# A change to a kernel

A Trainium2 kernel in raw Bass. Each change is traced through the code before it is run; then its result is given, and at the end why.

## The inputs

The reference program's inputs, by name, type and shape:

~~~text
L0_attn_a_x: float32 [4, 1024, 128]
L0_attn_a_Wk: float32 [128, 128]
L0_attn_a_Wq: float32 [128, 128]
L0_attn_a_Wv: float32 [128, 128]
L0_attn_a_Wo: float32 [128, 128]
L0_attn_a_bo: float32 [128]
L0_attn_a_kln_w: float32 [8]
L0_attn_a_kln_b: float32 [8]
L0_attn_a_qln_w: float32 [8]
L0_attn_a_qln_b: float32 [8]
L0_attn_b_ternary_factor_u: float32 [1024, 128]
L0_attn_b_ternary_factor_v: float32 [1024, 128]
L0_ffn_ln1_g: float32 [128]
L0_ffn_ln1_b: float32 [128]
L0_ffn_attn_w: float32 [128, 128]
L0_ffn_ln2_g: float32 [128]
L0_ffn_ln2_b: float32 [128]
L0_ffn_gate_w: float32 [8, 128]
L0_ffn_gate_proj: float32 [8, 512, 128]
L0_ffn_up_proj: float32 [8, 512, 128]
L0_ffn_down_proj: float32 [8, 128, 512]
~~~

## The kernel

This version passes the check below. Parts that the changes do not touch are left out, as marked.

~~~python
from contextlib import ExitStack
import concourse.bass as bass
from concourse import mybir
F32 = mybir.dt.float32
F32R = mybir.dt.float32r
BF16 = mybir.dt.bfloat16
U32 = mybir.dt.uint32
I32 = mybir.dt.int32
ALU = mybir.AluOpType
ACT = mybir.ActivationFunctionType
AX = mybir.AxisListType
P = 128
BATCH, SEQ, DIM = 4, 1024, 128
TILES = SEQ // P
ALL = BATCH * TILES
HALF = 512
# ... lines 17 to 22 left out
CH, RANK = 16, 64
MSG_SCALE = 0.03125
EXPERTS, INTER = 8, 512
# ... lines 26 to 28 left out
TOP = 2
UNROLL = 8
HALVES = 2
FULL_NB = TOP * ALL // HALVES - (EXPERTS - 1)
# ... lines 33 to 46 stand in the diff
    def __init__(self, eng, sem, base=0):
        self.eng, self.sem, self.base, self.n = eng, sem, base, 0
# ... lines 49 to 52 left out
def row_moments(dve, link, stats, mean, spread, work, tiles, spread_twice=None):
# ... lines 54 to 56 left out
    link(dve.scalar_tensor_tensor(out=work, in0=work, scalar=0.25, in1=work, op0=ALU.mult, op1=ALU.mult))
    link(dve.tensor_tensor(spread, stats[:, 0:tiles, 2], stats[:, 0:tiles, 5], ALU.add))
    link(dve.scalar_tensor_tensor(out=spread, in0=spread, scalar=1.0 / DIM, in1=work, op0=ALU.mult, op1=ALU.add))
# ... lines 60 to 71 left out
def half_deviations(act, k, a):
    _, plain, twice = half_columns(a)
    both = k["x_dev"][:, plain.start:twice.stop]
    return act.activation(both, both, ACT.Sqrt)
def half_scales(dve, link, k, a):
    mine, plain, twice = half_columns(a)
    both = slice(plain.start, twice.stop)
# ... lines 79 to 84 left out
def clear_semaphores(nc, sems, drained=True):
    with nc.Block(no_gpsimd_drain=not drained) as block:
        @block.gpsimd
        def _(pool):
            numbers = sorted(s.num for s in sems)
            while numbers:
# ... lines 91 to 93 left out
                pool.sem_clear(range(numbers[0], numbers[0] + n))
                del numbers[:n]
def setup_phase(nc, d, k):
    with ExitStack() as ctx, ExitStack() as phase:
        def sb(name, shape, dt=F32):
            return ctx.enter_context(nc.sbuf_tensor(name, shape, dt))
        sems = []
        def sem(name):
            sems.append(ctx.enter_context(nc.semaphore(name)))
            return sems[-1]
# ... lines 104 to 167 left out
        def _(pool):
# ... lines 169 to 176 left out
            pool.memset(k["ones"][:, :], 1.0).then_inc(below_ones, 1)
# ... lines 178 to 183 left out
            pool.tensor_scalar(centring[:, :], k["ones"][:, :], -1.0 / DIM, None, ALU.mult).then_inc(centring_part, 1)
# ... lines 185 to 248 left out
def attention_phase(nc, d, k):
# ... lines 250 to 252 left out
    SCORE_UNITS, MAX_UNITS = 38, 39
# ... lines 254 to 257 left out
    with ExitStack() as ctx, ExitStack() as phase:
        def sb(name, shape, dt=F32):
            return ctx.enter_context(nc.sbuf_tensor(name, shape, dt))
        sems = []
        def sem(name):
            sems.append(ctx.enter_context(nc.semaphore(name)))
            return sems[-1]
# ... lines 265 to 288 left out
        x_in, rows_clear, link_sem, var_ready, dev_ready, z_ready, stack_ready, shift_ready = (
# ... lines 290 to 332 left out
        def sequence(g, prev, prep, follows):
# ... lines 334 to 337 left out
            for i in range(SCORE_UNITS):
# ... lines 339 to 359 left out
                if follows and begin <= i <= end:
                    upto = -(-MAX_UNITS * (i - begin + 1) // (end - begin + 1))
# ... lines 362 to 791 left out
        def _(dve):
# ... lines 793 to 855 left out
            def maxima_unit(u, n):
# ... lines 857 to 859 left out
                dve.tensor_reduce(maxima[:, qt, h:h + heads, part], src, AX.X, ALU.max).then_inc(u.free(), 1)
# ... lines 861 to 870 left out
            def normalise(u, link, g, n):
# ... lines 872 to 876 left out
                dve.tensor_tensor(o_tok[:, mine, g * GROUP:(g + 1) * GROUP, :], o[:, :, :, 0:HD],
                                  o_den[:, mine, :].unsqueeze(3).broadcast_to([P, HALF_T, GROUP, HD]), ALU.mult).then_inc(u.free(), 1)
# ... lines 879 to 949 left out
            before = link.n
            for b in range(BATCH - 1):
                link, u = Link(dve, link_sem, before + b * LINKS_BATCH), Units(b, UNITS_BEFORE)
# ... lines 953 to 957 left out
            link, u = Link(dve, link_sem, before + b * LINKS_BATCH), Units(b, UNITS_BEFORE)
# ... lines 959 to 970 left out
def moe_phase(nc, d, k, name, first_time, out_dram=None, first_half=0):
# ... lines 972 to 977 left out
    FACTOR_PARTS = CH * DIM // HALF
# ... lines 979 to 986 stand in the diff
    SUM_PARTS = 2 * (GROUPS_ALL - GROUPS_BEFORE)
    SUMS_FROM, BACK_AFTER, ADDS_FROM, ADDS_PAIR = 18, HALF_NB + 12, HALF_NB + 7, 3
    with ExitStack() as ctx, ExitStack() as phase:
        def sb(n, shape, dt=F32):
            return ctx.enter_context(nc.sbuf_tensor(f"{name}_{n}", shape, dt))
        sems = []
        def sem(n):
            sems.append(ctx.enter_context(nc.semaphore(f"{name}_{n}")))
            return sems[-1]
        def pair(n):
            return [ctx.enter_context(nc.psum_tensor(f"{name}_{n}{i}", [P, HALF], F32)) for i in range(2)]
# ... lines 998 to 1002 left out
        rows = [k["rows0"], sb("rows1", [P, HALF_TILES, ROW])]
        logits, pick, other, chosen = (sb(n, [P, ALL, EXPERTS]) for n in ("logits", "pick", "other", "chosen"))
        count0, count1, place = (sb(n, [P, HALF_TILES, EXPERTS]) for n in ("count0", "count1", "place"))
        rank = sb("rank", [P, EXPERTS])
        blocks_int = sb("blocks_int", [P, EXPERTS], U32)
# ... lines 1008 to 1014 stand in the diff
        expert_of = sb("expert_of", [1, NB], I32)
        row_of32, row_of = sb("row_of32", [P, TOP, ALL]), sb("row_of", [P, TOP, ALL], U32)
# ... lines 1017 to 1021 left out
# ... lines 1022 to 1034 stand in the diff
        gate, up, out = pair("gate"), pair("up"), pair("out")
        inner_turn = out
        t_turn, y_ps = (ctx.enter_context(nc.psum_tensor(f"{name}_{n}", [P, HALF], F32)) for n in ("t_turn", "y_ps"))
        tally = [t_turn, y_ps]
# ... lines 1039 to 1041 left out
        link_sem, stats_done, var_ready, dev_ready, scale_ready = (
            sem(n) for n in ("link", "stats_done", "var_ready", "dev_ready", "scale_ready"))
# ... lines 1044 to 1046 left out
            sem(n) for n in ("y_done", "norm_ready", "turn_full", "normT_ready", "product_full", "product_free"))
# ... lines 1048 to 1053 stand in the diff
            sems.extend(scattered)
        loaded = [sem(f"loaded{i}") for i in range(UNROLL)]
        t_turned, t32_ready, goes_ready, t_hi_ready, t_lo_ready, gate_full, up_full, inner_turned, y_full, y_ready = (
            sem(n) for n in ("t_turned", "t32_ready", "goes_ready", "t_hi_ready", "t_lo_ready", "gate_full", "up_full",
                             "inner_turned", "y_full", "y_ready"))
# ... lines 1059 to 1072 left out
        block = phase.enter_context(nc.Block(no_gpsimd_drain=first_time))
# ... lines 1074 to 1093 left out
        def _(sp):
# ... lines 1095 to 1109 left out
            def load(n):
                sp.dma_start(t_rows[n % UNROLL][:, :], sent_rows[n * P:(n + 1) * P, :]).then_inc(loaded[n % UNROLL], 16)
# ... lines 1112 to 1117 left out
            def bring_back(a):
                sp.wait_ge(x_summed, SUM_PARTS)
                for i, s in enumerate(scattered):
                    sp.wait_ge(s, scattered_by((HALF_NB, NB)[a], i))
# ... lines 1122 to 1136 left out
            for n in range(UNROLL, NB):
                if n == FULL_NB:
                    sp.wait_ge(sent[1], 16 * SENT)
                sp.wait_ge(goes_ready, n - UNROLL + 1)
# ... lines 1141 to 1146 left out
            if first_time:
                sp.wait_ge(weights_kept, 16 * KEPT * len(prepared))
                for i, s in enumerate(scattered):
                    sp.wait_ge(s, scattered_by(NB, i))
# ... lines 1151 to 1164 left out
        def _(pe):
# ... lines 1166 to 1174 left out
            def head(a):
# ... lines 1176 to 1185 left out
                for i, g in enumerate(mine):
# ... lines 1187 to 1197 left out
                        mm.then_inc(product_full, 1)
                    for c in beside(a, i):
                        turn_weight(c)
            def count(a):
# ... lines 1202 to 1211 stand in the diff
                for c in range(2):
                    turn_weight(c)
            if not first_half:
                count(0)
            if first_time:
# ... lines 1217 to 1223 stand in the diff
                pe.wait_ge(factors_scaled, 1)
                for i in range(FACTOR_PARTS):
                    for j in range(HALF // DIM):
# ... lines 1227 to 1237 stand in the diff
            def products(to, w, e, i):
                cols = ds(e * INTER, INTER)
                pe.matmul(to[:, :], t_lo[i][:, :], w_hi[w][:, cols], start=True, stop=False)
                pe.matmul(to[:, :], t_hi[i][:, :], w_hi[w][:, cols], start=False, stop=False)
                return pe.matmul(to[:, :], t_hi[i][:, :], w_lo[w][:, cols], start=False, stop=True)
# ... lines 1243 to 1249 left out
                mm.then_inc(inner_turned, 1)
# ... lines 1251 to 1257 stand in the diff
                for ib in range(BLOCKS):
                    mm = pe.matmul(y_ps[:, 0:DIM], innerT[p][:, ib * P:(ib + 1) * P], w_down[:, ds(e * INTER + ib * DIM, DIM)],
# ... lines 1260 to 1268 stand in the diff
            for b in range(NB):
# ... lines 1270 to 1291 left out
        def _(act):
# ... lines 1293 to 1308 left out
            def keep_rows(a):
                act.wait_ge(second_scaled, a + 1 - first_half)
                for g in groups(a):
                    for t in range(GTOK):
                        at, mine = g * GTOK + t, g * GTOK + t - a * HALF_TILES
                        ins = act.activation(rows[a][:, mine, 0:DIM], h[:, at * DIM:(at + 1) * DIM], ACT.Identity,
                                             bias=away2[:, mine:mine + 1], scale=rstd2[:, mine:mine + 1])
                    ins.then_inc(norm_kept, 1)
# ... lines 1317 to 1323 left out
            def head(a):
                mine = groups(a)
                if a:
                    act.wait_ge(scale_ready, 1)
                for g in mine[:2]:
                    normalise(g)
                for i, g in enumerate(mine):
                    act.wait_ge(turn_full, g - GROUPS_BEFORE + 1)
                    act.activation(normT[g % 2][:, :], gate[g % 2][:, :], ACT.Identity, bias=k["ident"][:, P - 1:P],
                                   scale=k["below"][:, P - 1:P]).then_inc(normT_ready, 1)
                    if g + 2 in mine:
# ... lines 1335 to 1364 stand in the diff
                act.wait_ge(t32_ready, b + 1)
# ... lines 1366 to 1386 left out
            if first_time:
                act.wait_ge(var_ready, 4)
                act.activation(k["x_dev"][:, tiles(0)], k["x_dev"][:, tiles(0)], ACT.Sqrt).then_inc(dev_ready, 1)
        @block.gpsimd
        def _(pool):
# ... lines 1392 to 1406 left out
            def send(a, j):
                t, n = j // TOP, j % TOP
                to = k["early_rows"][:, n, t:t + 1] if first_half and not a else row_of[:, n, a * HALF_TILES + t:a * HALF_TILES + t + 1]
                pool.indirect_dma_start(sent_rows[:, :], bass.IndirectOffsetOnAxis(ap=to, axis=0),
# ... lines 1411 to 1418 stand in the diff
            else:
# ... lines 1420 to 1424 left out
            pool.wait_ge(places_ready, HALVES - first_half)
# ... lines 1426 to 1440 left out
        def _(dve):
# ... lines 1442 to 1456 left out
            def head(a):
                for i, g in enumerate(groups(a)):
# ... lines 1459 to 1469 left out
                    if i:
                        dve.wait_ge(added, PAIRS * (g - GROUPS_BEFORE))
# ... lines 1472 to 1481 stand in the diff
                row_moments(dve, link, k["stats"][:, tiles(a), :], mean2[:, :], spread2[:, :], work2[:, :], HALF_TILES).then_inc(var_ready, 1)
                values, (_, plain, twice) = logits[:, tiles(a), :], half_columns(a)
                link(dve.tensor_tensor(slope[:, :], k["x_rstd"][:, plain], k["x_dev"][:, twice], ALU.mult))
# ... lines 1485 to 1491 stand in the diff
                dve.scalar_tensor_tensor(out=away2[:, :], in0=mean2[:, :], scalar=-1.0, in1=rstd2[:, :],
                                         op0=ALU.mult, op1=ALU.mult).then_inc(second_scaled, 1)
# ... lines 1494 to 1507 stand in the diff
                                         op0=ALU.mult, op1=ALU.mult).then_inc(scale_ready, 1)
            def over_experts(column):
                return column.unsqueeze(2).broadcast_to([P, HALF_TILES, EXPERTS])
            def pick_first(dst, values, top, at):
                link(dve.tensor_reduce(top, values, AX.X, ALU.max))
# ... lines 1513 to 1517 left out
            def choose(a):
                mine = tiles(a)
                values, ours, others = logits[:, mine, :], pick[:, mine, :], other[:, mine, :]
                pick_first(ours, values, best[:, mine], rows[a][:, :, DIM + 1])
                link(dve.scalar_tensor_tensor(out=values, in0=ours, scalar=MASKED, in1=values, op0=ALU.mult, op1=ALU.add))
# ... lines 1523 to 1533 stand in the diff
                return column.unsqueeze(1).broadcast_to([P, HALF_TILES, EXPERTS])
            def scan(a):
                _, tile_counts = tallies(a)
                src, dst = count0, count1
                link(dve.tensor_copy(src[:, :, :], tile_counts))
                reach = 1
                while reach < HALF_TILES:
                    dve.tensor_copy(dst[:, 0:reach, :], src[:, 0:reach, :])
                    link(dve.tensor_tensor(dst[:, reach:, :], src[:, reach:, :], src[:, 0:HALF_TILES - reach, :], ALU.add))
                    src, dst, reach = dst, src, 2 * reach
                return src
            def blocks_of(a, counts):
                earlier_rows, tile_counts = tallies(a)
                rows_of = counts[:, HALF_TILES - 1, :]
                if a:
                    dve.scalar_tensor_tensor(out=blocks_int[:, :], in0=open_rows[:, :], scalar=-1.0, in1=rows_of, op0=ALU.add, op1=ALU.add)
                else:
                    dve.tensor_copy(blocks_int[:, :], rows_of)
                link(dve.tensor_tensor(place[:, :, :], counts[:, :, :], tile_counts, ALU.subtract))
                dve.tensor_scalar(blocks_int[:, :], blocks_int[:, :], P.bit_length() - 1, None, ALU.logical_shift_right)
                link(dve.tensor_tensor(place[:, :, :], place[:, :, :], earlier_rows, ALU.add))
                fulls, opened = parts[:, 0, :], parts[:, 1, :]
                link(dve.tensor_copy(fulls, blocks_int[:, :]))
                if not a:
                    link(dve.scalar_tensor_tensor(out=rest[:, :], in0=fulls, scalar=-float(P), in1=rows_of, op0=ALU.mult, op1=ALU.add))
                    link(dve.tensor_scalar(opened, rest[:, :], 0.0, None, ALU.is_gt))
                made = EXPERTS if a else 2 * EXPERTS
                flat_parts, *flat_reach = (w[:, :, :].rearrange("p n e -> p (n e)")[:, 0:made] for w in (parts, reach0, reach1))
                src, dst, reach = flat_parts, flat_reach[0], 1
                while reach < made:
                    dve.tensor_copy(dst[:, 0:reach], src[:, 0:reach])
                    link(dve.tensor_tensor(dst[:, reach:], src[:, reach:], src[:, 0:made - reach], ALU.add))
                    src, dst, reach = dst, flat_reach[dst is flat_reach[0]], 2 * reach
                return src
            def placed(a, upto):
                fulls = parts[:, 0, :]
                if a:
                    dve.tensor_tensor(place[:, :, :], place[:, :, :], over_tiles(open_rows[:, :]), ALU.add)
                    link(dve.scalar_tensor_tensor(out=firsts[:, 2, :], in0=upto, scalar=half_blocks[:, 0:1], in1=fulls, op0=ALU.add, op1=ALU.subtract))
                    dve.tensor_scalar(beyond[:, :, :], place[:, :, :], float(P), None, ALU.is_ge)
                    link(dve.scalar_tensor_tensor(out=jump[:, :], in0=firsts[:, 2, :], scalar=-1.0, in1=firsts[:, 1, :], op0=ALU.add, op1=ALU.subtract))
                else:
                    flat_parts = parts[:, :, :].rearrange("p n e -> p (n e)")
                    link(dve.tensor_tensor(firsts[:, 0:2, :].rearrange("p n e -> p (n e)"), upto, flat_parts, ALU.subtract))
                    dve.scalar_tensor_tensor(out=beyond[:, :, :], in0=over_tiles(fulls), scalar=float(P), in1=place[:, :, :], op0=ALU.mult, op1=ALU.is_le)
                    link(dve.tensor_tensor(jump[:, :], firsts[:, 1, :], upto[:, 0:EXPERTS], ALU.subtract))
            def rows_placed(a):
                mine = tiles(a)
                dve.scalar_tensor_tensor(out=place[:, :, :], in0=over_tiles(firsts[:, a, :]), scalar=float(P), in1=place[:, :, :], op0=ALU.mult, op1=ALU.add)
                link(dve.tensor_tensor(beyond[:, :, :], beyond[:, :, :], over_tiles(jump[:, :]), ALU.mult))
                link(dve.scalar_tensor_tensor(out=place[:, :, :], in0=beyond[:, :, :], scalar=float(P), in1=place[:, :, :], op0=ALU.mult, op1=ALU.add))
                for n, one in enumerate((pick[:, mine, :], other[:, mine, :])):
                    ins = dve.tensor_tensor(places_of[:, n, :, :], one, place[:, :, :], ALU.mult)
                link(ins)
                for n in range(TOP):
                    ins = dve.tensor_reduce(row_of32[:, n, mine], places_of[:, n, :, :], AX.X, ALU.add)
                link(ins)
                dve.tensor_copy(row_of[:, :, mine], row_of32[:, :, mine]).then_inc(places_ready, 1)
            def carry(upto):
# ... lines 1593 to 1607 stand in the diff
                dve.tensor_scalar(code_of[:, made], expert_sum[:, made], -1.0, float(EXPERTS + 1), ALU.mult, ALU.add)
                dve.tensor_scalar(expert_of[:, made], expert_sum[0:1, made], -1.0, None, ALU.add).then_inc(table_ready, 1)
            def shares():
                dve.wait_ge(table_ready, 1)
                dve.wait_ge(ratio_ready, 1)
# ... lines 1613 to 1644 stand in the diff
                if b >= 2:
                    dve.wait_ge(t_lo_ready, b - 1)
# ... lines 1647 to 1661 stand in the diff
                    dve.wait_ge(first_added, t + 1)
# ... lines 1663 to 1681 left out
            for b in range(NB):
# ... lines 1683 to 1688 left out
                    dve.wait_ge(inner_turned, b - 1)
# ... lines 1690 to 1707 stand in the diff
            for b in (NB - 2, NB - 1):
                result(b)
            if first_time:
                dve.wait_ge(token_done, HALF_TILES)
                link(stats_of(k["x"], HALF_TILES - 1))
                row_moments(dve, link, k["stats"][:, tiles(0), :], k["x_mean"][:, tiles(0)], k["x_dev"][:, tiles(0)], k["x_work"][:, :],
                            HALF_TILES).then_inc(var_ready, 1)
                dve.wait_ge(dev_ready, 4)
# ... lines 1716 to 1723 left out
        clear_semaphores(nc, sems, not first_time)
def message_phase(nc, k):
# ... lines 1726 to 1732 left out
    EARLY = ALL // HALVES
    EARLY_GROUPS = EARLY // GTOK
    COLS = GTOK * DIM
# ... lines 1736 to 1742 stand in the diff
        sems = []
        def sem(n):
            sems.append(ctx.enter_context(nc.semaphore(f"m_{n}")))
            return sems[-1]
        def ps(n, width):
            return ctx.enter_context(nc.psum_tensor(f"m_{n}", [P, width], F32))
# ... lines 1749 to 1768 left out
        ROUTE = EARLY * EXPERTS
# ... lines 1770 to 1774 left out
        at_block = flat_z[:, 3 * ROUTE:3 * ROUTE + FULL_NB * EXPERTS].rearrange("p (n e) -> p n e", e=EXPERTS)
        expert_sum = flat_z[:, 5 * ROUTE:5 * ROUTE + FULL_NB]
# ... lines 1777 to 1785 left out
        best, second, open_rows, half_blocks, firsts = (k[n] for n in ("best", "second", "open_rows", "half_blocks", "firsts"))
        f_ps = [ps(f"f_ps{s}", SEQ) for s in range(2)]
        v2_ps, v1_ps = ps("v2_ps", HALF), ps("v1_ps", HALF)
        unit = [ps(f"unit{i}", HALF) for i in range(2)]
        link_sem, var_ready, dev_ready, z_ready, z_full, zT_high, zT_ready = (
            sem(n) for n in ("link", "var_ready", "dev_ready", "z_ready", "z_full", "zT_high", "zT_ready"))
# ... lines 1792 to 1805 left out
        chosen_ready, counts_full, counts_taken, places_ready = (
            sem(n) for n in ("chosen_ready", "counts_full", "counts_taken", "places_ready"))
        landed = [sem(f"landed{i}") for i in range(2)]
        scattered = k["scattered", "f1"]
        sems.extend(scattered)
# ... lines 1811 to 1848 left out
        def _(sp):
            for to, of in ((slice(0, RANK), slice(RANK, P)), (slice(RANK, P), slice(0, RANK))):
                sp.dma_start(swapped_uv[to, :], k["uv"][of, :]).then_inc(factors_swapped, 16)
# ... lines 1852 to 1866 left out
            for i, s in enumerate(scattered):
                sp.wait_ge(s, scattered_by(NB, i))
# ... lines 1869 to 1884 left out
        def _(pe):
# ... lines 1886 to 1893 left out
            def factors(m, p, b, c):
# ... lines 1895 to 1897 left out
                for i in range(2):
# ... lines 1899 to 1903 left out
                    pe.matmul(unit[i][:, :], w_hi[p][:, :], zT_lo[:, cols], start=False, stop=True).then_inc(uv_full, 1)
# ... lines 1905 to 1910 left out
            def head_products(n, i):
                pe.wait_ge(msg_added, 2 * (n - 2) + 2)
                pe.wait_ge(head_normT_ready, i + 1)
                for j in range(STEPS[i][1] - STEPS[i][0]):
                    mm = pe.matmul(unit[1][:, j * HEAD_COLS:(j + 1) * HEAD_COLS], head_normT[:, j * P:(j + 1) * P], k["head_w"][:, :],
                                   start=True, stop=True)
                mm.then_inc(head_product, 1)
            def count(n):
                pe.wait_ge(msg_added, 2 * (n - 2) + 2)
# ... lines 1920 to 1927 stand in the diff
                    for a in range(2):
                        rows = slice(a * RANK, (a + 1) * RANK)
                        to, part = unit[a][:, t * RANK:(t + 1) * RANK], tile_of(uv32[rows, :], t)
                        if t:
                            mm = pe.transpose(to, part, k["ident"][rows, rows])
# ... lines 1933 to 1969 left out
            def message(n, taken, count):
# ... lines 1971 to 1973 left out
                for i in range(2):
                    pe.wait_ge(taken, count + i)
# ... lines 1976 to 1994 left out
            def body(b, c, n, p):
# ... lines 1996 to 2008 left out
                if sent_at(b, c, COUNT_AT):
                    pe.wait_ge(counts_taken, 1)
# ... lines 2011 to 2041 left out
        def _(act):
            def deviation(i):
                mine = slice(i * LATE, (i + 1) * LATE)
                act.wait_ge(var_ready, i)
                act.activation(dev[:, mine], spread[:, mine], ACT.Sqrt).then_inc(dev_ready, 1)
            def high_z(b):
                for i in range(2):
                    act.wait_ge(z_full, 2 * b + i + 1)
                    act.copy(permuted(zT_hi[:, :], i), natural(unit[i][:, :])).then_inc(zT_high, 1)
# ... lines 2051 to 2094 left out
            def keep_rows(i):
                act.wait_ge(early_summed, i // 2 + 1)
                act.wait_ge(second_scaled, 1)
                for t in range(2 * i, 2 * i + 2):
                    ins = act.activation(rows0[:, t, 0:DIM], rows0[:, t, 0:DIM], ACT.Identity, bias=away2[:, t:t + 1], scale=rstd2[:, t:t + 1])
                ins.then_inc(rows_kept, 1)
# ... lines 2101 to 2147 left out
                pool.tensor_tensor(passed[:, 0:1], k["ones"][:, 0:1], k["ones"][:, 0:1], ALU.add)
                for i, src in enumerate(sides):
                    ins = pool.tensor_tensor(fin_hi[:, i, :], src, k["ones"][:, :], ALU.mult)
                ins.then_inc(fin_high, 1)
                pool.wait_ge(fin_high, n + 1)
                pool.tensor_tensor(passed[:, 1:2], k["ones"][:, 0:1], k["ones"][:, 0:1], ALU.add)
# ... lines 2154 to 2193 left out
        def _(dve):
            flat_stats = k["stats"][:, :, :].rearrange("p t s -> p (t s)")
            link = Link(dve, link_sem)
            def moments(i):
                mine = slice(i * LATE, (i + 1) * LATE)
                row_moments(dve, link, k["stats"][:, mine, :], mean[:, mine], spread[:, mine], work[:, mine], LATE).then_inc(var_ready, 1)
            def scale(i):
                mine = slice(i * LATE, (i + 1) * LATE)
                dve.wait_ge(dev_ready, i)
# ... lines 2203 to 2267 left out
            def add_to_x(b):
                for i in range(2):
                    dve.wait_ge(msg_full, 2 * b + i + 1)
                    x4 = k["x"][:, b * TILES * DIM + i * HALF:b * TILES * DIM + (i + 1) * HALF]
                    dve.tensor_tensor(x4, x4, unit[i][:, :], ALU.add).then_inc(x_added, 1)
# ... lines 2273 to 2322 left out
                dve.tensor_tensor(chosen, pick, other, ALU.add).then_inc(chosen_ready, 1)
# ... lines 2324 to 2331 stand in the diff
                while reach < EARLY:
# ... lines 2333 to 2346 left out
            def route_firsts():
# ... lines 2348 to 2354 left out
                upto, fulls, opened = src, parts[:, 0, :], parts[:, 1, :]
# ... lines 2356 to 2372 left out
            def early_table():
                bounds = [P, FULL_NB, EXPERTS]
                numbers = k["numbers"][:, 0:FULL_NB].unsqueeze(2).broadcast_to(bounds)
                link(dve.tensor_tensor(at_block, numbers, firsts[:, 0, :].unsqueeze(1).broadcast_to(bounds), ALU.is_ge))
                link(dve.tensor_reduce(expert_sum, at_block, AX.X, ALU.add))
                dve.tensor_scalar(k["early_code"][:, :], expert_sum, -1.0, float(EXPERTS + 1), ALU.mult, ALU.add)
                dve.tensor_scalar(k["early_expert"][:, :], expert_sum[0:1, :], -1.0, None, ALU.add)
# ... lines 2380 to 2457 left out
def hybrid_kernel(nc, d, out):
# ... lines 2459 to 2461 left out
    k = {"back_rows": nc.dram_tensor("back_rows", (DUMP + RING * TOP * P, DIM), F32, kind="Internal").ap()}
    k["weights"] = [nc.dram_tensor(f"weights_{n}", (P, UNITS * P), F32 if n == "down" else F32R, kind="Internal").ap()
                    for n in ("gate_hi", "up_hi", "gate_lo", "up_lo", "down")]
    for name in ("f1", "f2"):
        k["sent_rows", name] = nc.dram_tensor(f"{name}_sent_rows", (NB * P, ROW), F32, kind="Internal").ap()
# ... lines 2467 to 2473 stand in the diff
                            "head_w": ([P, HEAD_COLS], F32), "gate_bias": ([P, EXPERTS], F32),
                            "x_mean": ([P, ALL], F32), "x_away": ([P, ALL], F32), "x_work": ([P, ALL // HALVES], F32),
                            "x_dev": ([P, 2 * ALL], F32), "x_rstd": ([P, 2 * ALL], F32),
                            "below": ([P, P], F32), "ones": ([P, P], F32), "sent_to": ([P, ALL], F32)})
# ... lines 2478 to 2519 left out
~~~

## The check

Each version is built for the chip and then run in the instruction-level simulator with its race detector on. The run must end, and the outputs must be finite and agree with the reference within bounds. A version can fail by a data race, a semaphore race, a deadlock, NaN or inf, wrong values, a read of memory that it has not written, or a refusal by the build. The simulator fills memory that was never written with NaN and refuses most reads of bytes that still belong to an earlier tile. The race detector takes semaphore waits and drains, with what follows from them, as order. Queue order serves between TensorE's matmuls and transposes, except in the row-tile case below; on another engine it does not order a compute instruction's write after an earlier compute instruction's read, whatever the distance. It also counts as data races, when nothing orders them, two engines on one PSUM bank and 32-partition quadrant, reads included; two matmuls from different row tiles of one tiling mode into one bank and quadrant; and two Pool instructions in which different Q7 cores both read or both write the same 16 partitions, the cores being counted from each operand's start partition. A wait on an engine's compute instruction covers its earlier compute instructions. Most reads of SBUF or PSUM bytes last written under another tensor's name are refused, padding included.

## Change 1, to the kernel above

~~~diff
--- before.py
+++ after.py
@@ -33,14 +33,16 @@
 HALF_NB = TOP * ALL // HALVES + EXPERTS - 1
 NB = TOP * ALL + EXPERTS - 1
 RING = 4
+RESULTS = 10
+GOES = 16
 ROW = DIM + 2
 DUMP = TOP * ALL * P
 CLEARED = range(0, NB, RING)
 HEAD_COLS = DIM + 2 * EXPERTS
 ZONES = 3
-EARLY_SENDS = 13
+EARLY_SENDS = 12
 def scattered_by(blocks, i):
-    return 16 * len(range(i, blocks, RING))
+    return 16 * len(range(i, blocks, RESULTS))
 def ds(start, size):
     return bass.DynSlice(start, size)
 class Link:
@@ -979,8 +981,7 @@
     HALF_TILES = ALL // HALVES
     FLAT = HALF_TILES * EXPERTS
     SENT = TOP * HALF_TILES
-    LEAD = 4 if first_half else 14
-    SENDS_EACH = 1 + first_half
+    LEAD, SENDS_EACH = 8, 2
     PAIRS = GTOK // 2
     GROUPS_BEFORE = first_half * HALF_GROUPS
     SUM_COLS = ALL * DIM // (2 * GROUPS_ALL)
@@ -1008,7 +1009,7 @@
         parts, reach0, reach1 = (sb(n, [P, 2, EXPERTS]) for n in ("parts", "reach0", "reach1"))
         rest, jump = (sb(n, [P, EXPERTS]) for n in ("rest", "jump"))
         open_rows, firsts, half_blocks = k["open_rows"], k["firsts"], k["half_blocks"]
-        kept_tallies = sb("kept_tallies", [P, 2, HALF_TILES, EXPERTS]) if first_half else None
+        kept_tallies = sb("kept_tallies", [P, 2, HALF_TILES, EXPERTS])
         beyond, places_of = sb("beyond", [P, HALF_TILES, EXPERTS]), sb("places_of", [P, TOP, HALF_TILES, EXPERTS])
         at_block = sb("at_block", [P, NB, ZONES * EXPERTS])
         expert_sum, zone, code_of = sb("expert_sum", [P, NB]), sb("zone", [P, NB]), sb("code_of", [P, NB])
@@ -1022,13 +1023,13 @@
         w_hi, w_lo = ([sb(f"w_{part}{i}", [P, UNITS * P], F32R) for i in range(2)] for part in ("hi", "lo"))
         w_down = sb("w_down", [P, UNITS * DIM])
         t_rows = [sb(f"t_rows{i}", [P, ROW]) for i in range(UNROLL)]
-        goes_to = [sb(f"goes_to{i}", [P, 1], U32) for i in range(UNROLL)]
+        goes_to = [sb(f"goes_to{i}", [P, 1], U32) for i in range(GOES)]
         t32 = [sb(f"t32{i}", [P, P]) for i in range(2)]
         t_hi, t_lo = ([sb(f"{n}{i}", [P, P], F32R) for i in range(2)] for n in ("t_hi", "t_lo"))
         silu = [sb(f"silu{i}", [P, HALF]) for i in range(2)]
         inner = [sb(f"inner{i}", [P, HALF]) for i in range(2)]
         innerT = [sb(f"innerT{i}", [P, HALF]) for i in range(2)]
-        y_rows = [sb(f"y_rows{i}", [P, DIM]) for i in range(RING)]
+        y_rows = [sb(f"y_rows{i}", [P, DIM]) for i in range(RESULTS)]
         sent_rows, back_rows = k["sent_rows", name], k["back_rows"]
         flat_rows = [r[:, :, :].rearrange("p t e -> p (t e)") for r in rows]
         norm, normT = inner, silu
@@ -1048,6 +1049,7 @@
         norm_kept, gap_ready, ratio_ready = (sem(n) for n in ("norm_kept", "gap_ready", "ratio_ready"))
         chosen_ready, counts_full, counts_taken, places_ready, table_ready, x_summed = (
             sem(n) for n in ("chosen_ready", "counts_full", "counts_taken", "places_ready", "table_ready", "x_summed"))
+        numbers_full, early_ready = sem("numbers_full"), sem("early_ready")
         sent, scattered = (k[n, name] for n in ("sent", "scattered"))
         if not first_time:
             sems.extend(sent)
@@ -1202,10 +1204,9 @@
                 pe.wait_ge(chosen_ready, a + 1 - first_half)
                 flat = chosen[:, tiles(a), :].rearrange("p t e -> p (t e)")
                 pe.matmul(tally[a][:, 0:FLAT], k["below"][:, :], flat, start=True, stop=True)
-                mm = pe.matmul(tally[a][:, FLAT:2 * FLAT], k["ones"][:, :], flat, start=True, stop=True)
-                if not first_half:
-                    mm = pe.matmul(tally[a][:, 2 * FLAT:2 * FLAT + P], k["ones"][:, :], k["below"][:, :], start=True, stop=True)
-                mm.then_inc(counts_full, 1)
+                pe.matmul(tally[a][:, FLAT:2 * FLAT], k["ones"][:, :], flat, start=True, stop=True).then_inc(counts_full, 1)
+                if not a:
+                    pe.matmul(tally[a][:, 2 * FLAT:2 * FLAT + P], k["ones"][:, :], k["below"][:, :], start=True, stop=True).then_inc(numbers_full, 1)
             if not first_half:
                 head(0)
             if first_time:
@@ -1217,7 +1218,6 @@
                 for c in range(2, DOWNS):
                     turn_weight(c)
             head(1)
-            count(1)
             if first_time:
                 pe.wait_ge(weight_free, CHUNKS - DOWNS)
                 pe.wait_ge(down_taken, DOWNS)
@@ -1227,11 +1227,12 @@
                         at = i * HALF + j * DIM
                         mm = pe.transpose(factor_bank[i][:, j * P:(j + 1) * P], k["uv"][:, at:at + DIM], k["ident"][:, :])
                     mm.then_inc(factors_turned, 1)
+                count(1)
                 pe.wait_ge(factors_kept, FACTOR_PARTS)
+                pe.wait_ge(early_ready, 1)
             else:
+                count(1)
                 pe.wait_ge(weights_in, 16 * PIECES * len(prepared))
-            if not first_half:
-                pe.wait_ge(table_ready, 1)
             def turn_rows(b):
                 pe.wait_ge(loaded[b % UNROLL], 16 * (b // UNROLL + 1))
                 pe.transpose(t_turn[:, 0:P], t_rows[b % UNROLL][:, 0:DIM], k["ident"][:, :]).then_inc(t_turned, 1)
@@ -1251,7 +1252,7 @@
             def down(b, e):
                 p = b % 2
                 pe.wait_ge(innerT_ready[p], b // 2 + 1)
-                if first_half and not b:
+                if not b:
                     pe.wait_ge(counts_taken, 1)
                 if b:
                     pe.wait_ge(y_ready, b)
@@ -1260,9 +1261,9 @@
                                    start=(ib == 0), stop=(ib == BLOCKS - 1))
                 mm.then_inc(y_full, 1)
             def expert(b):
-                if first_half and b == FULL_NB:
+                if b == FULL_NB:
                     pe.wait_ge(table_ready, 1)
-                src = k["early_expert"] if first_half and b < FULL_NB else expert_of
+                src = k["early_expert"] if b < FULL_NB else expert_of
                 return pe.value_load(src[0:1, b:b + 1], min_val=0, max_val=EXPERTS - 1)
             experts = {0: expert(0)}
             turn_rows(0)
@@ -1335,30 +1336,28 @@
                         normalise(g + 2)
                     if a:
                         plain_rows(g)
-                    elif i == 2:
-                        act.wait_ge(var_ready, 1)
-                        half_deviations(act, k, 1).then_inc(dev_ready, 1)
                     for c in beside(a, i):
                         weight_high(c)
-                act.wait_ge(var_ready, 2 + a - first_half)
+                act.wait_ge(var_ready, 1 + 2 * a - first_half)
                 act.activation(dev2[:, :], spread2[:, :], ACT.Sqrt).then_inc(dev_ready, 1)
-            if first_half:
-                act.wait_ge(var_ready, 1)
-                half_deviations(act, k, 1).then_inc(dev_ready, 1)
-            else:
+            if not first_half:
                 head(0)
                 keep_rows(0)
             if first_time:
                 for c in range(DOWNS):
                     weight_high(c)
+            act.wait_ge(var_ready, 2 - first_half)
+            half_deviations(act, k, 1).then_inc(dev_ready, 1)
             head(1)
-            keep_rows(1)
-            if first_time:
+            if not first_time:
+                keep_rows(1)
+            else:
                 act.wait_ge(factors_in, 32)
                 act.activation(k["uv"][:, :], k["uv"][:, :], ACT.Identity, scale=MSG_SCALE).then_inc(factors_scaled, 1)
                 for i in range(FACTOR_PARTS):
                     act.wait_ge(factors_turned, i + 1)
                     act.copy(k["uvT"][:, i * HALF:(i + 1) * HALF], factor_bank[i][:, :]).then_inc(factors_kept, 1)
+                keep_rows(1)
             act.wait_ge(gap_ready, 1)
             act.activation(ratio[:, :], second[:, :], ACT.Exp).then_inc(ratio_ready, 1)
             def high_rows(b):
@@ -1411,8 +1410,8 @@
                                         rows[a][:, t, :], None).then_inc(sent[a], 16)
             def scatter(n):
                 pool.wait_ge(y_ready, n + 1)
-                pool.indirect_dma_start(back_rows[:, :], bass.IndirectOffsetOnAxis(ap=goes_to[n % UNROLL][:, :], axis=0),
-                                        y_rows[n % RING][:, :], None).then_inc(scattered[n % RING], 16)
+                pool.indirect_dma_start(back_rows[:, :], bass.IndirectOffsetOnAxis(ap=goes_to[n % GOES][:, :], axis=0),
+                                        y_rows[n % RESULTS][:, :], None).then_inc(scattered[n % RESULTS], 16)
             if first_half:
                 for j in range(EARLY_SENDS, SENT):
                     send(0, j)
@@ -1472,10 +1471,6 @@
                         group_stats(h, g - 1).then_inc(stats_done, 1)
                     for c in beside(a, i):
                         weight_low(c)
-                    if not a and i == 0:
-                        late_moments()
-                    if not a and i == 3:
-                        late_scales()
                 dve.wait_ge(added, PAIRS * (g - GROUPS_BEFORE + 1))
                 group_stats(h, g).then_inc(stats_done, 1)
                 dve.wait_ge(stats_done, HALF_GROUPS * (a + 1 - first_half))
@@ -1485,7 +1480,7 @@
                 dve.wait_ge(product_free, PAIRS * (g - GROUPS_BEFORE + 1))
                 link(dve.tensor_tensor(values, raw_logits[:, tiles(a), EXPERTS:], over_experts(slope[:, :]), ALU.mult))
                 link(dve.tensor_tensor(values, values, raw_logits[:, tiles(a), 0:EXPERTS], ALU.add))
-                dve.wait_ge(dev_ready, 2 + a - first_half)
+                dve.wait_ge(dev_ready, 1 + 2 * a - first_half)
                 if a and not first_half:
                     dve.wait_ge(norm_kept, HALF_GROUPS)
                 link(dve.reciprocal(rstd2[:, :], dev2[:, :]))
@@ -1494,14 +1489,15 @@
                 link(dve.tensor_tensor(values, values, over_experts(rstd2[:, :]), ALU.mult))
                 biases = k["gate_bias"][:, :].unsqueeze(1).broadcast_to([P, HALF_TILES, EXPERTS])
                 link(dve.tensor_tensor(values, values, biases, ALU.add))
-            def late_moments():
+            def late_sums():
                 for t in range(LAST, ALL):
                     ins = stats_of(k["x"], t)
                 ins.then_inc(last_stats, 1)
+            def late_moments():
                 dve.wait_ge(last_stats, 1)
                 half_moments(dve, link, k, 1).then_inc(var_ready, 1)
             def late_scales():
-                dve.wait_ge(dev_ready, 1)
+                dve.wait_ge(dev_ready, 2 - first_half)
                 link(half_scales(dve, link, k, 1))
                 mine, plain, _ = half_columns(1)
                 dve.scalar_tensor_tensor(out=y_away[:, :], in0=k["x_mean"][:, mine], scalar=-1.0, in1=k["x_rstd"][:, plain],
@@ -1523,11 +1519,11 @@
                 pick_first(others, values, second[:, mine], first_at[:, mine])
                 dve.tensor_tensor(chosen[:, mine, :], ours, others, ALU.add).then_inc(chosen_ready, 1)
             def tallies(a):
-                if first_half:
+                if a:
                     return kept_tallies[:, 0, :, :], kept_tallies[:, 1, :, :]
                 return tuple(tally[a][:, i * FLAT:(i + 1) * FLAT].rearrange("p (t e) -> p t e", e=EXPERTS) for i in range(2))
             def take_counts(a):
-                dve.wait_ge(counts_full, 1)
+                dve.wait_ge(counts_full, a + 1 - first_half)
                 dve.tensor_copy(kept_tallies[:, :, :, :].rearrange("p n t e -> p (n t e)"), tally[a][:, 0:2 * FLAT]).then_inc(counts_taken, 1)
                 dve.wait_ge(counts_taken, 1)
             def over_tiles(column):
@@ -1593,15 +1589,24 @@
                 dve.tensor_copy(half_blocks[:, :], upto[:, 2 * EXPERTS - 1:2 * EXPERTS])
                 link(dve.tensor_scalar(open_rows[:, :], parts[:, 1, :], -float(P), float(P), ALU.mult, ALU.add))
                 link(dve.tensor_tensor(open_rows[:, :], open_rows[:, :], rest[:, :], ALU.add))
-            def table_sums(a):
-                made = slice(first_half * FULL_NB, NB)
+            def early_table():
+                bounds = [P, FULL_NB, EXPERTS]
+                dve.wait_ge(numbers_full, 1)
+                link(dve.tensor_copy(k["numbers"][:, :], tally[0][:, 2 * FLAT:2 * FLAT + NB]))
+                numbers = k["numbers"][:, 0:FULL_NB].unsqueeze(2).broadcast_to(bounds)
+                link(dve.tensor_tensor(at_block[:, 0:FULL_NB, 0:EXPERTS], numbers, firsts[:, 0, :].unsqueeze(1).broadcast_to(bounds), ALU.is_ge))
+                link(dve.tensor_reduce(expert_sum[:, 0:FULL_NB], at_block[:, 0:FULL_NB, 0:EXPERTS], AX.X, ALU.add))
+                dve.tensor_scalar(k["early_code"][:, :], expert_sum[:, 0:FULL_NB], -1.0, float(EXPERTS + 1), ALU.mult, ALU.add)
+                dve.tensor_scalar(k["early_expert"][:, :], expert_sum[0:1, 0:FULL_NB], -1.0, None, ALU.add).then_inc(early_ready, 1)
+            def table_sums():
+                made = slice(FULL_NB, NB)
                 bounds = [P, NB - made.start, ZONES * EXPERTS]
-                numbers = k["numbers"][:, made] if first_half else tally[a][:, 2 * FLAT:2 * FLAT + NB]
+                numbers = k["numbers"][:, made]
                 starts = firsts[:, :, :].rearrange("p n e -> p (n e)").unsqueeze(1).broadcast_to(bounds)
                 link(dve.tensor_tensor(at_block[:, made, :], numbers.unsqueeze(2).broadcast_to(bounds), starts, ALU.is_ge))
                 link(dve.tensor_reduce(expert_sum[:, made], at_block[:, made, :], AX.X, ALU.add))
             def table_codes():
-                made = slice(first_half * FULL_NB, NB)
+                made = slice(FULL_NB, NB)
                 for _ in range(ZONES - 1):
                     link(dve.tensor_scalar(zone[:, made], expert_sum[:, made], float(EXPERTS), -float(EXPERTS), ALU.is_gt, ALU.mult))
                     link(dve.tensor_tensor(expert_sum[:, made], expert_sum[:, made], zone[:, made], ALU.add))
@@ -1613,32 +1618,26 @@
                 link(dve.tensor_scalar(share[:, :], ratio[:, :], 1.0, None, ALU.add))
                 link(dve.reciprocal(share[:, :], share[:, :]))
                 link(dve.tensor_tensor(ratio[:, :], ratio[:, :], share[:, :], ALU.mult))
-            def route(a):
-                choose(a)
-                dve.wait_ge(counts_full, a + 1)
-                upto = blocks_of(a, scan(a))
-                placed(a, upto)
-                rows_placed(a)
-                if a:
-                    table_sums(a)
-                    table_codes()
-                else:
-                    carry(upto)
-            if first_half:
-                late_moments()
-                late_scales()
             for a in range(first_half, HALVES):
                 dve.tensor_copy(rows[a][:, :, DIM], k["sent_to"][:, tiles(a)])
-            for a in range(first_half, HALVES):
-                head(a)
-                if first_half:
-                    choose(a)
-                    take_counts(a)
-                else:
-                    route(a)
+            if first_half:
+                late_sums()
+                late_moments()
+            else:
+                head(0)
+                choose(0)
+                late_sums()
+                dve.wait_ge(counts_full, 1)
+                upto = blocks_of(0, scan(0))
+                placed(0, upto)
+                rows_placed(0)
+                late_moments()
+                carry(upto)
+                early_table()
+            late_scales()
+            head(1)
+            choose(1)
             dve.tensor_tensor(second[:, :], second[:, :], best[:, :], ALU.subtract).then_inc(gap_ready, 1)
-            if not first_half:
-                shares()
             def rows_in(b):
                 p, slot = b % 2, b % UNROLL
                 dve.wait_ge(t_turned, b + 1)
@@ -1647,15 +1646,15 @@
                 dve.tensor_scalar(t32[p][:, :], t_turn[:, 0:P], k["ln_cols"][:, 2:3], k["ln_cols"][:, 3:4],
                                   ALU.mult, ALU.add).then_inc(t32_ready, 1)
                 codes = k["early_code"] if first_half and b < FULL_NB else code_of
-                dve.scalar_tensor_tensor(out=goes_to[slot][:, :], in0=t_rows[slot][:, DIM + 1:DIM + 2], scalar=codes[:, b:b + 1],
+                dve.scalar_tensor_tensor(out=goes_to[b % GOES][:, :], in0=t_rows[slot][:, DIM + 1:DIM + 2], scalar=codes[:, b:b + 1],
                                          in1=t_rows[slot][:, DIM:DIM + 1], op0=ALU.not_equal, op1=ALU.add).then_inc(goes_ready, 1)
                 dve.wait_ge(t_hi_ready, b + 1)
                 dve.tensor_tensor(t_lo[p][:, :], t32[p][:, :], t_hi[p][:, :].bitcast(F32), ALU.subtract).then_inc(t_lo_ready, 1)
             def result(b):
                 dve.wait_ge(y_full, b + 1)
-                if b >= RING:
-                    dve.wait_ge(scattered[b % RING], 16 * (b // RING))
-                dve.tensor_copy(y_rows[b % RING][:, :], y_ps[:, 0:DIM]).then_inc(y_ready, 1)
+                if b >= RESULTS:
+                    dve.wait_ge(scattered[b % RESULTS], 16 * (b // RESULTS))
+                dve.tensor_copy(y_rows[b % RESULTS][:, :], y_ps[:, 0:DIM]).then_inc(y_ready, 1)
             def add_choice(a, at, t, n):
                 xs = k["x"][:, ds(t * DIM, DIM)]
                 if n:
@@ -1690,18 +1689,19 @@
                 dve.tensor_tensor(inner[p][:, :], silu[p][:, :], up[p][:, :], ALU.mult).then_inc(inner_ready[p], 1)
                 if b >= 2:
                     result(b - 2)
-                if first_half and b == 0:
+                if b == 0:
+                    take_counts(1)
                     counts = scan(1)
-                if first_half and b == 1:
+                if b == 1:
                     upto = blocks_of(1, counts)
-                if first_half and b == 2:
+                if b == 2:
                     placed(1, upto)
                     rows_placed(1)
-                if first_half and b == 4:
-                    table_sums(1)
-                if first_half and b == 5:
+                if b == 4:
+                    table_sums()
+                if b == 5:
                     table_codes()
-                if first_half and b == 6:
+                if b == 6:
                     shares()
                 if ADDS_FROM <= b < ADDS_FROM + ADDS_PAIR * HALF_TILES // 2:
                     add_beside(b - ADDS_FROM)
@@ -1736,7 +1736,7 @@
     ROUTED = BATCH // HALVES
     STEPS = ((0, 3), (3, 6), (6, 9), (9, 12), (12, 14), (14, 16))
     SCALED_AT, STEPS_FROM, SECOND_AT, KEPT_FROM = 2, 4, 11, 13
-    COUNT_AT, SENT_FROM = 1, 3
+    COUNT_AT, SENT_FROM = 2, 4
     with ExitStack() as ctx, ExitStack() as phase:
         def sb(n, shape, dt=F32):
             return ctx.enter_context(nc.sbuf_tensor(f"m_{n}", shape, dt))
@@ -1920,8 +1920,7 @@
                 pe.wait_ge(chosen_ready, 1)
                 flat = chosen.rearrange("p t e -> p (t e)")
                 pe.matmul(unit[1][:, 0:ROUTE], k["below"][:, :], flat, start=True, stop=True)
-                pe.matmul(unit[1][:, ROUTE:2 * ROUTE], k["ones"][:, :], flat, start=True, stop=True)
-                pe.matmul(unit[1][:, 2 * ROUTE:2 * ROUTE + P], k["ones"][:, :], k["below"][:, :], start=True, stop=True).then_inc(counts_full, 1)
+                pe.matmul(unit[1][:, ROUTE:2 * ROUTE], k["ones"][:, :], flat, start=True, stop=True).then_inc(counts_full, 1)
             def by_token(m):
                 pe.wait_ge(uv_taken, 2 * m + 2)
                 for t in range(TILES):
@@ -2324,8 +2323,8 @@
             def take_counts():
                 dve.wait_ge(counts_full, 1)
                 for i, to in enumerate((earlier_rows, tile_counts)):
-                    dve.tensor_copy(to, unit[1][:, i * ROUTE:(i + 1) * ROUTE].rearrange("p (t e) -> p t e", e=EXPERTS))
-                dve.tensor_copy(k["numbers"][:, :], unit[1][:, 2 * ROUTE:2 * ROUTE + NB]).then_inc(counts_taken, 1)
+                    ins = dve.tensor_copy(to, unit[1][:, i * ROUTE:(i + 1) * ROUTE].rearrange("p (t e) -> p t e", e=EXPERTS))
+                ins.then_inc(counts_taken, 1)
                 dve.wait_ge(counts_taken, 1)
             def scan_counts():
                 src, dst, reach = tile_counts, counts[0], 1
@@ -2467,7 +2466,7 @@
     with ExitStack() as whole:
         for name in ("f1", "f2"):
             k["sent", name] = [whole.enter_context(nc.semaphore(f"{name}_sent{i}")) for i in range(HALVES)]
-            k["scattered", name] = [whole.enter_context(nc.semaphore(f"{name}_scattered{i}")) for i in range(RING)]
+            k["scattered", name] = [whole.enter_context(nc.semaphore(f"{name}_scattered{i}")) for i in range(RESULTS)]
         allocate(whole, k, {"x": ([P, ALL * DIM], F32),
                             "stats": ([P, ALL, 6], F32),
                             "ident": ([P, P], F32), "ln_cols": ([P, 4], F32),
~~~

### Trace

1. The hunks, in order.
- Constants: `RESULTS = 10`, `GOES = 16`, `EARLY_SENDS` 13 to 12; `scattered_by` steps by `RESULTS`.
- `LEAD, SENDS_EACH = 8, 2` for both MoE phases.
- `kept_tallies` is allocated in both phases.
- `goes_to` has 16 tiles and `y_rows` has 10.
- New semaphores `numbers_full` and `early_ready`.
- PE `count`: `counts_full` moves to the second matmul. A third matmul, for `a == 0`, writes `tally[0]` columns 256:384 and increments `numbers_full`.
- PE `count(1)` moves behind the factor transposes; `early_ready` is waited there, and the `table_ready` wait goes.
- PE `down` and `expert` lose their `first_half` conditions.
- ACT: `half_deviations` sits before `head(1)`, with new `var_ready` counts; `keep_rows(1)` follows the factors when `first_time`.
- Pool `scatter` uses mod 16 and mod 10.
- DVE `head`: late work removed; `dev_ready` counts changed; `late_sums` split off.
- DVE `tallies` and `take_counts` go by `a`; `early_table` is new; `table_sums` and `table_codes` make only `FULL_NB:NB`.
- DVE main order rewritten; `rows_in` and `result` take new ring sizes; trips 0 to 6 route half 1 in both phases.
- Message phase: `COUNT_AT, SENT_FROM = 2, 4`; the numbers matmul and its copy are removed.
- `k["scattered", name]` has 10 semaphores.

2. Sizes. `FULL_NB = 2*32//2 - 7 = 25`, `HALF_NB = 39`, `NB = 71`, `HALF_TILES = 16`, `FLAT = 128`. The y ring grows by 6*512 = 3072 bytes per partition, and `kept_tallies` is 2*16*8*4 = 1024 bytes in the phase that lacked it. The total cannot be formed, since many allocations are left out. The numbers matmul ends at column 256+128 = 384, inside one 512-column bank, and `NB` = 71 columns of it are read. Both bounds hold.

3. Result ring. Can `y_rows[b % 10]` be overwritten before its scatter ends? `result(b)` waits `scattered[b % 10]` for `16 * (b // 10)`. At b=10 that is slot 0 at 16, the scatter of block 0. At b=37 it is slot 7 at 48, for blocks 7, 17 and 27. At b=70 it is slot 0 at 112, for seven earlier blocks. One slot has one scatter in flight, so the full-multiple rule of the Trainium skill's DMA page holds. The closing waits use `scattered_by` with the same step, and enumerate ten semaphores.

4. Index ring. `goes_to[b % 16]` is rewritten at b=16 while scatter 0 might still read it. DVE has by then passed at least `result(10)` if `rows_in` runs no more than a few blocks ahead, and `result(10)` waits for scatter 0. The trip that calls `rows_in` is left out, but the margin is six blocks. No fault is shown.

5. `var_ready` and `dev_ready`. With `first_half = 0`, DVE increments `var_ready` in `head(0)` (1), `late_moments` (2), `head(1)` (3) and the tail (4). ACT waits 1, then `2 - 0 = 2`, then `1 + 2 = 3`, then 4. DVE waits `dev_ready` 1, 2, 3, 4 in that order. With `first_half = 1`, late moments give 1 and `head(1)` gives 2; ACT waits `2 - 1 = 1` and `1 + 2 - 1 = 2`. Counts match, with no cycle between these two engines.

6. Moving PE `count(1)`. It writes `tally[1]`, which is `y_ps`, after the factor transposes. Does it need ACT's `keep_rows(1)`? `chosen_ready` 2 comes from `choose(1)`, which needs `head(1)` and `keep_rows(0)` through `norm_kept`, both ahead of the factor work. ACT raises `factors_scaled` before `keep_rows(1)`. No cycle appears. `down(0)` waits `counts_taken` 1, raised by `take_counts(1)` at trip 0, before any `result`. That closes the `y_ps` overwrite.

7. The third matmul in `count(0)`. PE issues the `below` matmul to columns 0:128, then the `ones` matmul to 128:256 with `.then_inc(counts_full, 1)`, then `pe.matmul(tally[a][:, 2 * FLAT:2 * FLAT + P], ...).then_inc(numbers_full, 1)`. All three lie in `tally[0]`, i.e. `t_turn`, one 2 KiB bank, on all four quadrants. DVE, with `first_half = 0`, runs `choose(0)`, `late_sums()`, `dve.wait_ge(counts_full, 1)`, then `scan(0)`. `tallies(0)` returns PSUM views for `a = 0`, so `link(dve.tensor_copy(src[:, :, :], tile_counts))` reads columns 128:256 of that bank.

8. Is that read ordered against the third matmul? The wait on `counts_full` covers the first two matmuls only; the third is later on PE. `dve.wait_ge(numbers_full, 1)` stands in `early_table`, after `scan`, `blocks_of`, `placed`, `rows_placed`, `late_moments` and `carry`. `choose(0)` precedes the matmuls and `late_sums` waits for nothing on PE. The link waits are DVE's own. `blocks_of` reads the bank again in `tile_counts` and `earlier_rows`, also before the `numbers_full` wait in `early_table`. In the other direction PE issues the third matmul straight after the second, with no wait on DVE. The Trainium skill's PSUM page says disjoint columns of one bank and quadrant still collide, between a TensorE write and a VectorE read, and that the guard must be by bank. Before the change `counts_full` sat on the last of the three, so this opening is new. The check counts it as a data race whatever the timing.

9. Whether the phase with `first_half = 0` runs: its call is left out, but the default is `first_half=0`, and the `first_time` branch of PE waits `early_ready`, incremented only in `early_table`, which runs only when `first_half` is 0. So the first MoE phase has to take this path.

10. `t_turn` later: `turn_rows(0)` follows `pe.wait_ge(early_ready, 1)`, and the last `tally[0]` read is the `numbers` copy before that increment. This overwrite is closed.

11. The code table. `table_codes` now writes `code_of[:, 25:71]` only, while `early_table` writes `k["early_code"]` for 0:25. `rows_in` still has `codes = k["early_code"] if first_half and b < FULL_NB else code_of`. In the first MoE phase, b=0 takes `code_of[:, 0:1]` as a scalar, which no printed line writes. That is a second fault: a never-written read or another tensor's bytes. Even at b=25, code written at trip 5 precedes its use. PE's `expert` was switched to `b < FULL_NB`, so only the DVE side is wrong.

12. Message phase. `k["numbers"]` is now written in `early_table` of the first MoE phase and read later by name, which holds if `k` keeps it throughout. `counts_full` there sits on the last of two matmuls into `unit[1]`, and the copies follow it. `counts_taken` on the second DVE copy covers the first. The positions behind `COUNT_AT` and `SENT_FROM` depend on lines left out.

13. Ranking. Two faults stand. The unordered bank access of step 8 is met while half 0 is routed, before any block is processed, and holds on every schedule because no semaphore connects the two. The unwritten `code_of` read of step 11 comes at block 0, after routing, and would show as a refused read if the run reached it. The forecast is a data race on the `t_turn` bank between the numbers matmul and DVE's read of the tallies.

Verdict before the run: it fails with a data race (chance of passing: 3 in 100).

### Result

The version failed with a data race.

~~~text
PsumBankConflict: PSUM bank conflict (core 0): DVE READ(f1_t_turn) and the earlier PE WRITE(f1_t_turn) both use PSUM bank 6, partitions 0-31, and nothing orders them: the earlier instruction is PE instruction #3365 and engine DVE is only synchronized with PE instructions through #3364.
Prior Instruction I-9976 :  PE Matmult out=[dt.float32@f1_t_turn_set+256:[[512, 128], [1, 128]]] in=[dt.float32@below_set:[[128, 128], [1, 128]], dt.float32@ones_set:[[128, 128], [1, 128]]] start_tensor_calc=True stop_tensor_calc=True tile_size=(128, 128) tile_position=(0, 0)  update:S[f1_numbers_full]++1
Current Instruction I-16235 : DVE TensorCopy wait:S[f1_counts_full]>=1 out=[dt.float32@f1_count0_set:[[128, 128], [1, 128]]] in=[dt.float32@f1_t_turn_set+128:[[512, 128], [1, 128]]]  update:S[f1_link]++1
~~~

## Trying a fix

Steps 7 and 8 found this: PE #3365 is the `numbers_full` matmul at `f1_t_turn` column 256, #3364 the `counts_full` one, and the DVE read at column 128 is `scan(0)`. The `numbers_full` wait must precede that read. Step 11's `code_of` slip is mended too.

~~~diff
--- before.py
+++ after.py
@@ -1592,5 +1592,4 @@
             def early_table():
                 bounds = [P, FULL_NB, EXPERTS]
-                dve.wait_ge(numbers_full, 1)
                 link(dve.tensor_copy(k["numbers"][:, :], tally[0][:, 2 * FLAT:2 * FLAT + NB]))
                 numbers = k["numbers"][:, 0:FULL_NB].unsqueeze(2).broadcast_to(bounds)
@@ -1628,5 +1627,5 @@
                 choose(0)
                 late_sums()
-                dve.wait_ge(counts_full, 1)
+                dve.wait_ge(numbers_full, 1)
                 upto = blocks_of(0, scan(0))
                 placed(0, upto)
@@ -1646,5 +1645,5 @@
                 dve.tensor_scalar(t32[p][:, :], t_turn[:, 0:P], k["ln_cols"][:, 2:3], k["ln_cols"][:, 3:4],
                                   ALU.mult, ALU.add).then_inc(t32_ready, 1)
-                codes = k["early_code"] if first_half and b < FULL_NB else code_of
+                codes = k["early_code"] if b < FULL_NB else code_of
                 dve.scalar_tensor_tensor(out=goes_to[b % GOES][:, :], in0=t_rows[slot][:, DIM + 1:DIM + 2], scalar=codes[:, b:b + 1],
                                          in1=t_rows[slot][:, DIM:DIM + 1], op0=ALU.not_equal, op1=ALU.add).then_inc(goes_ready, 1)
~~~

Waiting for `numbers_full` covers all three matmuls before DVE reads the bank, and PE next needs nothing from DVE to raise it, so no cycle arises. The later wait for `counts_full` at 2 keeps its count. Blocks 0 to 24 take written codes, ordered by later links. No space is added. The remaining risk is a hidden fault in the moved late work, the message phase's shifted positions or left-out lines. Chance of passing: 77 in 100.

The patched version failed with a data race.

~~~text
RaceCondition: Single-core race (core 0)
WRITE(back_rows) without proper synchronization with prior op WRITE(back_rows) that updates f1_scattered0 to 80, but this WRITE only waited on f1_scattered0 >= 64. Both are SDMA packets (numbered per (queue, engine) ring, over the whole run, in the order their producers registered them): prior is packet #104 on SWDGE queue 0 (qPoolDynamic) engine 8; current is packet #112 on SWDGE queue 0 (qPoolDynamic) engine 8: same ring (engine 8), but no packet from #104 up to (not including) #112 carries DMB or WB, and a bit on the later packet itself orders nothing before it. Remedy: DMB or WB on the ear [cut]
[cut]
~~~

### A second try, on top of the first

The first fault is gone: the run now reaches the f1 scatters, and another fault shows. `f1_scattered0` reaches 80 at block 40. Pool's ring numbers fit 64 sends before these two scatters: #104 is block 40, #112 block 48. `result(40)` waited for 64, while `result(48)` waits on slot 8 only. `back_rows` has `RING * TOP * P` rows past `DUMP`, so likely the padding rows of blocks equal mod `RING` = 4 share dump rows, as 40 and 48 do. `RESULTS = 10` removed the wait four blocks back. The repair can order block n behind n-4. Waiting in Pool's `scatter` does so, through 44, and leaves DVE all ten `y_rows`. Enlarging `RING` instead would rest on left-out clearing lines. The message is cut after its remedy begins.

~~~diff
--- before.py
+++ after.py
@@ -1411,4 +1411,6 @@
             def scatter(n):
                 pool.wait_ge(y_ready, n + 1)
+                if n >= RING:
+                    pool.wait_ge(scattered[(n - RING) % RESULTS], 16 * ((n - RING) // RESULTS + 1))
                 pool.indirect_dma_start(back_rows[:, :], bass.IndirectOffsetOnAxis(ap=goes_to[n % GOES][:, :], axis=0),
                                         y_rows[n % RESULTS][:, :], None).then_inc(scattered[n % RESULTS], 16)
~~~

Block 44 now waits for `scattered[0]` at 80, block 48 for `scattered[4]` at 80, so 40 lands before 48 is issued. The slot's next increment comes from block n+6, issued later by the same Pool, so each count is exact and no cycle arises. No space is added. The remaining risk is a later fault: half 1's routing inside the trips, the message phase's shifted positions, or dump rows shared in another way. Chance of passing: 82 in 100.

The patched version passed the check.

The run confirms that both orders suffice together with the `codes` edit; no hunk was tested alone, and the patched version was not run on a chip. The patch cures both races but orders more than needed: `scatter` waits four blocks back for every block from 4 on, full ones included, so at most four scatters are in flight where ten were possible. Waiting only from `FULL_NB` on would likely do. That padding rows share dump rows still rests on left-out lines, as does the pairing of packets #104 and #112 with blocks 40 and 48; the message names only `back_rows`, not the rows. If only padding that nothing reads lands in those rows, their order does not change the outputs; the printed lines do not settle this.

## Why change 1 failed

The deciding rule for the first fault is that a TensorE write and a VectorE read on one bank and quadrant need an order even at disjoint columns; the Trainium skill's PSUM page states it. Before the change `counts_full` sat on the last matmul of the group, so one wait covered the bank.

The second fault falls under another rule: a write after an earlier write is not ordered even within one DMA ring, so two scatters that may write the same rows of `back_rows` need a completion wait between them. Before the change `result(b)` waited for the scatter of block b-4, in step with `RING`. With `RESULTS` at 10 that wait went ten blocks back, while the dump space kept `RING * TOP * P` rows. The ring of source tiles stayed safe; the shared destination did not.

A chip is exposed to the first fault too: the PSUM page gives `PSUM_COLLISION`, status 1004 and wrong read data when the accesses overlap. Whether they overlap at this timing was not run.

The trace in hindsight. The forecast was right. Steps 7 and 8 decided it and hold.

Tested against the code, the sizes, ring targets (16, 48, 112) and the `var_ready` and `dev_ready` counts hold too. The `f1` names in the message settle step 9: the path with `first_half` 0 runs. Step 4 rested on left-out lines for how far `rows_in` runs ahead.

Step 11's second fault, `code_of[:, 0:1]` read although only columns 25:71 are written, stands in the code. It never showed in a run, as the bank conflict came first and the patched version drops `first_half` from the `codes` choice.

Step 3 tested the result ring for its source tiles alone. The trace did not ask where the scatters write, and so missed the race on `back_rows`, which showed once the bank conflict was gone.

To carry over. When a semaphore increment moves off the last matmul of a group into one PSUM bank, check every other-engine read or write of that bank between the earlier wait and the later one, even if the columns are disjoint. When a ring of DMA source tiles grows, check also what its old wait ordered at the destination.
